# A change to a kernel

A Trainium2 kernel in raw Bass. Each change is traced through the code before it is run; then its result is given, and at the end why.

## The inputs

From the reference program:

~~~python
kernel_name = 'mk_pixart_seq_d2_seqx_r8_760e96'
~~~

The reference program's inputs, by name, type and shape:

~~~text
x: float32 [64, 128, 128]
cond_1024: float32 [64, 128]
ctx_1024: float32 [64, 77, 128]
mask_BxS2_bf1: bool [64, 77]
mask_SxS_bk0: bool [128, 128]
L0_xcond_adaLN_W: float32 [128, 1152]
L0_xcond_adaLN_b: float32 [1152]
L0_xcond_norm1_w: float32 [128]
L0_xcond_qkv_W: float32 [128, 384]
L0_xcond_attn_out_W: float32 [128, 128]
L0_xcond_normc_w: float32 [128]
L0_xcond_cq_W: float32 [128, 128]
L0_xcond_ck_W: float32 [128, 128]
L0_xcond_cv_W: float32 [128, 128]
L0_xcond_co_W: float32 [128, 128]
L0_xcond_norm2_w: float32 [128]
L0_xcond_mlp_W1: float32 [128, 512]
L0_xcond_mlp_b1: float32 [512]
L0_xcond_mlp_W2: float32 [512, 128]
L0_xcond_mlp_b2: float32 [128]
L1_xcond_Wq: float32 [128, 128]
L1_xcond_bq: float32 [128]
L1_xcond_Wkv: float32 [128, 256]
L1_xcond_bkv: float32 [256]
L1_xcond_Wp: float32 [128, 128]
L1_xcond_bp: float32 [128]
L1_xcond_Wss_q: float32 [128, 256]
L1_xcond_bss_q: float32 [256]
L1_xcond_Wss_kv: float32 [128, 256]
L1_xcond_bss_kv: float32 [256]
~~~

## The kernel

This version passes the check below. Parts that the changes do not touch are left out, as marked.

~~~python
from contextlib import ExitStack
import numpy as np
import concourse.bass as bass
from concourse import mybir
F32 = mybir.dt.float32
F32R = mybir.dt.float32r
BF16 = mybir.dt.bfloat16
U8 = mybir.dt.uint8
ALU = mybir.AluOpType
ACT = mybir.ActivationFunctionType
AX_X = mybir.AxisListType.X
B, S, D = 64, 128, 128
SC = 77
H, HD = 16, 8
G = 4
NG = B // G
NT, NC = G * S, G * SC
F = 4 * D
# ... lines 19 to 24 stand in the diff
NVEC = 25
def for_groups(eng, body):
    body(0, 0)
    with eng.Fori(0, (NG - 2) // 2) as t:
        body(2 * t + 1, 1)
        body(2 * t + 2, 0)
    body(NG - 1, 1)
class Core:
    pass
def is_first(i):
    return isinstance(i, int) and i == 0
def is_last(i):
    return isinstance(i, int) and i == NG - 1
def wait_past(eng, sem, value, i, behind=0):
    if isinstance(value, int) and value <= 0:
        return
    eng.wait_ge(sem, value)
def setup_phase(nc, c, ins, ctx):
    s = lambda n: ctx.enter_context(nc.semaphore(n))
    loads = s("su_loads")
    zeroed, eyed, ready = s("su_zeroed"), s("su_eyed"), s("su_ready")
    psum_full, cond_t, silu_e, silu_d, copied = (s("su_psum_full"), s("su_cond_t"), s("su_silu_e"),
                                                 s("su_silu_d"), s("su_copied"))
    made, masks, mask_ps = s("su_made"), s("su_masks"), s("su_mask_ps")
    steps = s("su_steps")
    n_loads = [0]
    vec = lambda name, n=0: c.vec[:, c.vec_row[name] + n:c.vec_row[name] + n + 1]
    with nc.Block() as block:
        @block.sync
        def _(sp):
            def load(dst, src):
                sp.dma_start(dst, src).then_inc(loads, 16)
                n_loads[0] += 16
# ... lines 58 to 70 stand in the diff
                n = ins[name].shape[0] // 128
                load(c.vec_rows[first:first + n, :], ins[name].rearrange("(c p) -> c p", p=128))
            load(c.cos[:], ins["cos"])
            load(c.sin[:], ins["sin"])
            load(c.mask8[:].bitcast(mybir.dt.int32), ins["mask_SxS_bk0"])
            load(c.key8[0:B, :], ins["mask_BxS2_bf1"])
        @block.gpsimd
        def _(pool):
            nc.gpsimd.memset(c.eye[:], 0.0).then_inc(zeroed, 1)
            nc.gpsimd.memset(c.pick[:], 0.0).then_inc(zeroed, 1)
# ... lines 81 to 91 stand in the diff
            v.memset(c.mean[:], 1.0 / D)
# ... lines 93 to 108 stand in the diff
            v.tensor_scalar(c.key_rows[0:B, :], c.key8[0:B, :], -1.0, BIG, ALU.add, ALU.mult)
            v.tensor_scalar(c.cosq[:], c.cos[:], SCALE, None, ALU.mult)
            v.tensor_scalar(c.sinq[:], c.sin[:], SCALE, None, ALU.mult).then_inc(ready, 1)
            dve.wait_ge(psum_full, 1)
            v.tensor_copy(c.vec[:], c.ps_pj[1][:, 0:NVEC]).then_inc(cond_t, 1)
            v.tensor_copy(c.cond_t[:, 0, :], c.ps_pj[0][:, 0:B]).then_inc(cond_t, 1)
            dve.wait_ge(silu_e, 1)
            v.tensor_scalar(c.cond_t[:, 1, :], c.cond_t[:, 1, :], 1.0, None, ALU.add).then_inc(silu_d, 1)
            dve.wait_ge(silu_d, 1)
            v.reciprocal(c.cond_t[:, 1, :], c.cond_t[:, 1, :]).then_inc(silu_d, 1)
            dve.wait_ge(silu_d, 2)
            v.tensor_tensor(c.cond_t[:, 1, :], c.cond_t[:, 0, :], c.cond_t[:, 1, :], ALU.mult).then_inc(silu_d, 1)
            dve.wait_ge(mask_ps, 1)
            v.tensor_copy(c.mask_t[:], c.ps_mt16[:, 0:S])
            v.tensor_copy(c.key_bias[0:SC, :], c.ps_mt16[0:SC, S:S + B])
            for m in range(13):
                dve.wait_ge(made, m + 1)
                bias = c.vec[:, m:m + 1]
                v.tensor_scalar(c.mod[:, m, :], c.ps_pj[m % 2][:, 0:B], bias, None, ALU.add).then_inc(copied, 1)
            dve.wait_ge(copied, 13)
            for n, m in enumerate((1, 4, 7)):
                v.tensor_scalar(c.mod[:, m, :], c.mod[:, m, :], 1.0, vec("L0_xcond_norm%s_w" % "1c2"[n]), ALU.add, ALU.mult)
            v.tensor_scalar(c.mod[:, 9, :], c.mod[:, 9, :], 1.0, None, ALU.add)
            v.tensor_scalar(c.mod[:, 11, :], c.mod[:, 11, :], 1.0, None, ALU.add)
            dve.wait_ge(made, 14)
            v.tensor_scalar(c.bp[:], c.ps_pj[1][:, 0:1], vec("L1_xcond_bp"), None, ALU.add).then_inc(ready, 1)
        @block.scalar
        def _(act):
            a = nc.scalar
            act.wait_ge(loads, n_loads[0])
            for x in range(2):
                src = c.wqkv[:, D * x:D * x + D].rearrange("p (h t e) -> p h t e", t=2, e=4)
                dst = c.wrot[:, x, :].rearrange("p (h t e) -> p h t e", t=2, e=4)
                for t in range(2):
                    a.activation(dst[:, :, t, :], src[:, :, 1 - t, :], ACT.Copy)
            act.wait_ge(cond_t, 2)
            a.activation(c.cond_t[:, 1, :], c.cond_t[:, 0, :], ACT.Exp, scale=-1.0).then_inc(silu_e, 1)
        @block.tensor
        def _(pe):
            t = nc.tensor
            pe.wait_ge(loads, n_loads[0])
            pe.wait_ge(ready, 1)
            t.transpose(c.ps_pj[1][:, 0:NVEC], c.vec_rows[:], c.eye[0:NVEC, 0:NVEC])
            t.transpose(c.ps_pj[0][:, 0:B], c.cond[:], c.eye[0:B, 0:B]).then_inc(psum_full, 1)
            t.transpose(c.ps_mt16[:, 0:S], c.mask_nat[:], c.eye_bf[:])
            t.transpose(c.ps_mt16[0:SC, S:2 * S], c.key_rows[:], c.eye_bf[:]).then_inc(mask_ps, 1)
            pe.wait_ge(cond_t, 2)
            for m in range(13):
                if m == 9:
                    pe.wait_ge(silu_d, 3)
                if m >= 2:
                    pe.wait_ge(copied, m - 1)
                w = c.ada_w[:, D * m:D * m + D] if m < 9 else c.wss[:, (m - 9) // 2, D * ((m - 9) % 2):D * ((m - 9) % 2) + D]
# ... lines 162 to 168 stand in the diff
    turned_x, turned_c, kept_x, kept_c = s("ld_turned_x"), s("ld_turned_c"), s("ld_kept_x"), s("ld_kept_c")
    with nc.Block() as block:
        @block.sync
        def _(sp):
            def body(i, par):
                if not is_first(i) and not (isinstance(i, int) and i < 2):
                    sp.wait_ge(turned_c, i - 1)
                sp.dma_start(c.in_x[:, par], x[bass.ds(G * i, G)].rearrange("b s d -> s b d")).then_inc(came[par], 16)
                sp.dma_start(c.in_c[0:SC, par], ctx_in[bass.ds(G * i, G)].rearrange("b s d -> s b d")).then_inc(came[par], 16)
            body(0, 0)
            body(1, 1)
            with sp.Fori(1, NG // 2) as t:
                body(2 * t, 0)
                body(2 * t + 1, 1)
        def pairs(eng, body):
            body(0, 0, 0)
            body(1, 1, 0)
            with eng.Fori(1, NG // 2) as t:
                body(2 * t, 0, t)
                body(2 * t + 1, 1, t)
        @block.tensor
        def _(pe):
            def body(i, par, t):
# ... lines 192 to 195 left out
                for b in range(G):
                    m = nc.tensor.transpose(c.ps_st[par][:, S * b:S * b + S], c.in_x[:, par, b, :], c.eye[:])
                m.then_inc(turned_x, 1)
                for b in range(G):
                    m = nc.tensor.transpose(c.ps_nat[par][:, SC * b:SC * b + SC], c.in_c[0:SC, par, b, :], c.eye[0:SC, 0:SC])
# ... lines 201 to 203 left out
        def _(dve):
            def body(i, par, t):
                dve.wait_ge(turned_x, i + 1)
                nc.vector.tensor_copy(c.xt[:, bass.ds(NT * i, NT)], c.ps_st[par][:]).then_inc(kept_x, 1)
            pairs(dve, body)
        @block.scalar
        def _(act):
            def body(i, par, t):
                act.wait_ge(turned_c, i + 1)
                nc.scalar.activation(c.ct[:, bass.ds(NC * i, NC)], c.ps_nat[par][:, 0:NC], ACT.Copy).then_inc(kept_c, 1)
            pairs(act, body)
def norm_phase(nc, c, name, src, dst, n, factor, shift, ctx):
# ... lines 216 to 219 left out
    with nc.Block() as block:
        @block.tensor
        def _(pe):
            def centre(i, par):
                if not (isinstance(i, int) and i < 2):
                    pe.wait_ge(normed, i - 1)
                nc.tensor.matmul(c.ps_st[par][:, 0:w], c.centre[:], src[:, bass.ds(w * i, w)], start=True, stop=True).then_inc(centred, 1)
            def body(i, par):
                if not is_last(i):
# ... lines 229 to 243 left out
                if not (isinstance(i, int) and i < 2):
                    act.wait_ge(inverted, i - 1)
                nc.scalar.activation(c.sd[:, par, 0:w], c.ps_nat[par][:, 0:w], ACT.Sqrt, bias=c.eps[:]).then_inc(rooted, 1)
            for_groups(act, body)
        @block.vector
        def _(dve):
            def body(i, par):
                dve.wait_ge(rooted, i + 1)
                nc.vector.reciprocal(c.rs[:, par, 0:w], c.sd[:, par, 0:w]).then_inc(inverted, 1)
                dve.wait_ge(inverted, i + 1)
                nc.vector.tensor_tensor(c.xn[:, par, 0:w], c.ps_st[par][:, 0:w], c.rs[:, par, 0:w], ALU.mult).then_inc(normed, 1)
                dve.wait_ge(normed, i + 1)
                for b in range(G):
                    nc.vector.tensor_scalar(dst[:, bass.ds(w * i + n * b, n)], c.xn[:, par, n * b:n * b + n],
                                            c.mod[:, factor, bass.ds(G * i + b, 1)], c.mod[:, shift, bass.ds(G * i + b, 1)],
                                            ALU.mult, ALU.add)
            for_groups(dve, body)
def attention_phase(nc, c, name, ctx, *, nk, kv_src, wq, wk, wv, wo, rotate=False, q_bias=None,
                    k_bias=None, pair_mask=False, key_mask=False, gate=None, out_bias=None):
    s = lambda x: ctx.enter_context(nc.semaphore(name + x))
    pj_full = s("_pj_full")
# ... lines 265 to 273 stand in the diff
    st_full, exped, pv_done = s("_st_full"), s("_exped"), s("_pv_done")
    inverted, out_ready = s("_inverted"), s("_out_ready")
    wo_full, added = s("_wo_full"), s("_added")
# ... lines 277 to 283 stand in the diff
    uses = ([("q", wq, 0), ("q", c.wrot[:, 0, :], 1), ("k", wk, 0), ("k", c.wrot[:, 1, :], 1)] if rotate
            else [("q", wq, 0), ("k", wk, 0)])
    with nc.Block() as block:
        @block.tensor
        def _(pe):
            t = nc.tensor
            def bank_free(i, u, par):
                v = u - 2
                if v >= 0:
                    group, use = i, v
                else:
                    group, use = i - 1, v + NP
                if small(group) and group < 0:
                    return
                if use < NV:
                    pe.wait_ge(pj_read_v, NV * group + use + 1)
                else:
                    pe.wait_ge(pj_read_a, group + 1)
            def project(i, par, u):
                bank = c.ps_pj[(par * NP + u) % 2]
                bank_free(i, u, par)
                if u < NV:
                    kind, w, _ = uses[u]
                    src, width = src_of[kind]
                    m = t.matmul(bank[:, 0:width], w, src[:, bass.ds(width * i, width)], start=True, stop=True)
                else:
                    pe.wait_ge(kv_here, i + 1)
                    for b in range(G):
                        m = t.matmul(bank[0:nk, D * b:D * b + D], c.kv_now[:, nk * b:nk * b + nk], wv,
                                     start=b == 0, stop=b == G - 1, skip_group_check=True)
                m.then_inc(pj_full, 1)
# ... lines 315 to 328 stand in the diff
                                 start=False, stop=True, skip_group_check=True)
                if key_mask:
                    m = t.matmul(kept, c.eye_bf[:, bass.ds(G * i + j, 1)].broadcast_to([128, S]),
                                 c.key_rows[:].unsqueeze(1).broadcast_to([128, 4, nk]),
# ... lines 333 to 352 stand in the diff
                if hh == 0:
                    pe.wait_ge(max_kept, step + 1)
                for g in range(4):
                    m = t.matmul(bank[0:nk, S * g:S * g + S], c.head_sel[rows, 4 * hh + g, 0:nk], c.mt[rows, j % 2, :],
                                 start=False, stop=g == 3, skip_group_check=True)
                m.then_inc(st_full, 1)
            def values(i, par, j, hh):
                step = G * i + j
                pe.wait_ge(exped, 4 * step + hh + 1)
                if hh == 0:
                    pe.wait_ge(pj_read_a, i + 1)
                for g in range(4):
                    out = c.ps_pomt[32 * g:32 * g + 32, :]
                    t.matmul(out[:, 0:S], c.vz[0:nk, par, j, g, 32 * hh:32 * hh + 32], c.p[0:nk, hh, S * g:S * g + S],
                             start=hh == 0, stop=hh == 3, skip_group_check=True)
                for g in range(4):
                    out = c.ps_pomt[32 * g:32 * g + 32, :]
                    m = t.matmul(out[:, S:2 * S], c.ones_z[0:nk, hh, :], c.p[0:nk, hh, S * g:S * g + S],
                                 start=False, stop=hh == 3, skip_group_check=True)
                m.then_inc(pv_done, 1)
            def project_out(i, par):
                pe.wait_ge(out_ready, G * i + G)
                if not (small(i) and i < 1):
                    pe.wait_ge(added, N_ADD * i)
                t.matmul(c.ps_wo[:], wo, c.ot[:, par, :], start=True, stop=True).then_inc(wo_full, 1)
            def body(i, par):
                for j in range(G):
                    if j < G - 1:
                        nxt = lambda hh, j=j: scores(i, par, j + 1, hh)
                    elif is_last(i):
# ... lines 383 to 389 stand in the diff
                    for u in todo:
                        project(i + 1, 1 - par, u)
                    scores_t(i, par, j, 0)
                    nxt(2)
                    scores_t(i, par, j, 1)
                    values(i, par, j, 0)
                    nxt(3)
                    scores_t(i, par, j, 2)
                    values(i, par, j, 1)
                    scores_t(i, par, j, 3)
                    values(i, par, j, 2)
                    if j == 0 and not is_first(i):
                        project_out(i - 1, 1 - par)
                    values(i, par, j, 3)
            for u in range(NP):
                project(0, 0, u)
            for hh in range(4):
                scores(0, 0, 0, hh)
            for_groups(pe, body)
            project_out(NG - 1, 1)
        @block.vector
        def _(dve):
            v = nc.vector
            def take(i, par, u):
                kind, _, half = uses[u]
                width = src_of[kind][1]
                x = 0 if kind == "q" else 1
                bank = c.ps_pj[(par * NP + u) % 2]
# ... lines 418 to 425 stand in the diff
                                    bank[:].rearrange("p (r n) -> p r n", n=64),
                                    table[:].unsqueeze(1).broadcast_to([128, 8, 64]), ALU.mult).then_inc(pj_read_v, 1)
                elif x == 0:
                    v.tensor_scalar(c.whole[:, x, 0:width], bank[:, 0:width], q_bias, SCALE, ALU.add, ALU.mult).then_inc(pj_read_v, 1)
                else:
                    v.tensor_scalar(c.whole[:, x, 0:width], bank[:, 0:width], k_bias, None, ALU.add).then_inc(pj_read_v, 1)
            def maxima(step, j):
# ... lines 433 to 449 stand in the diff
                v.reciprocal(c.rden[:], c.ps_pomt[:, S:2 * S]).then_inc(inverted, 1)
                dve.wait_ge(inverted, step + 1)
                if j == 0 and not (small(i) and i < 2):
                    dve.wait_ge(wo_full, i - 1)
                v.tensor_tensor(c.ot[:, par, S * j:S * j + S], c.ps_pomt[:, 0:S], c.rden[:], ALU.mult).then_inc(out_ready, 1)
            def add_out(i):
                dve.wait_ge(wo_full, i + 1)
                if gate is None:
                    xs = c.xt[:, bass.ds(NT * i, NT)]
                    v.scalar_tensor_tensor(out=xs, in0=c.ps_wo[:], scalar=out_bias, in1=xs, op0=ALU.add, op1=ALU.add).then_inc(added, 1)
                else:
                    for b in range(G):
                        xs = c.xt[:, bass.ds(NT * i + S * b, S)]
                        v.scalar_tensor_tensor(out=xs, in0=c.ps_wo[:, S * b:S * b + S], scalar=c.mod[:, gate, bass.ds(G * i + b, 1)],
# ... lines 464 to 472 stand in the diff
                        add_out(i - 1)
                    normalise(i, par, j)
                    if key_mask and j == 0 and not is_last(i):
                        v.tensor_copy(c.bias_now[0:nk, 1 - par, :], c.key_bias[0:nk, bass.ds(G * (i + 1), G)]).then_inc(biased, 1)
            if key_mask:
# ... lines 478 to 483 stand in the diff
        @block.scalar
        def _(act):
            a = nc.scalar
            def split_high(i, par, x):
# ... lines 488 to 509 stand in the diff
                if not (small(step) and step < 1):
                    act.wait_ge(pv_done, 4 * (step - 1) + hh + 1)
                if key_mask and j == 0 and hh == 0:
                    act.wait_ge(biased, i + 1)
                bias = c.bias_now[0:nk, par, j:j + 1] if key_mask else 0.0
                a.activation(c.p[0:nk, hh, :], c.ps_st[hh % 2][0:nk, :], ACT.Exp, bias=bias).then_inc(exped, 1)
            def body(i, par):
                for j in range(G):
                    keep_max(G * i + j, j)
                    exponentials(i, par, j, 0)
                    exponentials(i, par, j, 1)
                    if not is_last(i):
# ... lines 522 to 534 stand in the diff
        def _(pool):
            def body(i, par):
# ... lines 537 to 569 stand in the diff
        return i // 2
    return (i - par) // 2
def mlp_phase(nc, c, ctx):
    s = lambda x: ctx.enter_context(nc.semaphore("mlp" + x))
    up_full, gelued, down_full, gated, added = s("_up_full"), s("_gelued"), s("_down_full"), s("_gated"), s("_added")
    NF = F // 128
    with nc.Block() as block:
        @block.tensor
        def _(pe):
            banks = [c.ps_nat[0], c.ps_nat[1], c.ps_st[0], c.ps_st[1]]
            def up(i, f):
                if not (isinstance(i, int) and i < 1):
                    pe.wait_ge(gelued, NF * (i - 1) + f + 1)
                nc.tensor.matmul(banks[f][:], c.w1[:, 128 * f:128 * f + 128], c.ht[:, bass.ds(NT * i, NT)], start=True, stop=True).then_inc(up_full, 1)
            def body(i, par):
                if not (isinstance(i, int) and i < 2):
                    pe.wait_ge(gated, G * (i - 1))
                for f in range(NF):
                    if not is_last(i):
                        up(i + 1, f)
                    pe.wait_ge(gelued, NF * i + f + 1)
                    m = nc.tensor.matmul(c.ps_pj[par][:], c.w2[:, f, :], c.hid[par][f], start=f == 0, stop=f == NF - 1)
# ... lines 592 to 596 left out
        def _(act):
            banks = [c.ps_nat[0], c.ps_nat[1], c.ps_st[0], c.ps_st[1]]
            def body(i, par):
                if not (isinstance(i, int) and i < 2):
                    act.wait_ge(down_full, i - 1)
                for f in range(NF):
                    act.wait_ge(up_full, NF * i + f + 1)
                    nc.scalar.activation(c.hid[par][f], banks[f][:], ACT.Gelu_apprx_tanh, bias=c.vec[:, c.vec_row["L0_xcond_mlp_b1"] + f:c.vec_row["L0_xcond_mlp_b1"] + f + 1]).then_inc(gelued, 1)
            for_groups(act, body)
        @block.vector
        def _(dve):
            def body(i, par):
# ... lines 609 to 611 left out
                for b in range(G):
                    nc.vector.tensor_scalar(c.xn[:, par, S * b:S * b + S], c.ps_pj[par][:, S * b:S * b + S], c.vec[:, c.vec_row["L0_xcond_mlp_b2"]:c.vec_row["L0_xcond_mlp_b2"] + 1],
# ... lines 614 to 616 left out
        def _(pool):
            def body(i, par):
                pool.wait_ge(gated, G * (i + 1))
                xs = c.xt[:, bass.ds(NT * i, NT)]
                nc.gpsimd.tensor_tensor(xs, xs, c.xn[:, par, :], ALU.add).then_inc(added, 1)
            for_groups(pool, body)
def store_phase(nc, c, out, ctx):
    s = lambda x: ctx.enter_context(nc.semaphore("out" + x))
    fetched, turned, copied = s("_fetched"), s("_turned"), s("_copied")
    stored = [s("_stored0"), s("_stored1")]
    with nc.Block() as block:
        @block.scalar
        def _(act):
            def body(i, par):
                if not (isinstance(i, int) and i < 2):
                    act.wait_ge(turned, i - 1)
                nc.scalar.activation(c.ot[:, par, :], c.xt[:, bass.ds(NT * i, NT)], ACT.Copy).then_inc(fetched, 1)
            for_groups(act, body)
        @block.tensor
        def _(pe):
            def body(i, par):
                pe.wait_ge(fetched, i + 1)
                if not (isinstance(i, int) and i < 2):
                    pe.wait_ge(copied, i - 1)
                for b in range(G):
                    m = nc.tensor.transpose(c.ps_st[par][:, S * b:S * b + S], c.ot[:, par, S * b:S * b + S], c.eye[:])
# ... lines 643 to 645 left out
        def _(dve):
            def body(i, par):
                dve.wait_ge(turned, i + 1)
                if not (isinstance(i, int) and i < 2):
                    dve.wait_ge(stored[par], 16 * pair_no(i, par))
                nc.vector.tensor_copy(c.in_x[:, par].rearrange("p b d -> p (b d)"), c.ps_st[par][:]).then_inc(copied, 1)
            for_groups(dve, body)
        @block.sync
        def _(sp):
            def body(i, par):
                sp.wait_ge(copied, i + 1)
                sp.dma_start(out[bass.ds(G * i, G)].rearrange("b s d -> s b d"), c.in_x[:, par]).then_inc(stored[par], 16)
            for_groups(sp, body)
            sp.wait_ge(stored[0], 16 * NG // 2)
            sp.wait_ge(stored[1], 16 * NG // 2)
def two_layers(nc, ins, out):
    with ExitStack() as ctx:
        c = Core()
        def sb(name, shape, dt=F32):
            return ctx.enter_context(nc.sbuf_tensor(name, shape, dt))
        c.xt = sb("xt", [D, B * S])
        c.ht = sb("ht", [D, B * S])
        c.ct = sb("ct", [D, B * SC])
        c.wqkv = sb("wqkv", [D, 3 * D])
        c.wrot = sb("wrot", [D, 2, D])
        c.w0 = sb("w0", [D, 5, D])
        c.w1 = sb("w1", [D, F])
        c.w2 = sb("w2", [128, F // 128, D])
        c.wq = sb("wq", [D, D])
        c.wkv = sb("wkv", [D, 2 * D])
        c.wp = sb("wp", [D, D])
        c.vec = sb("vec", [128, NVEC])
        c.bp = sb("bp", [128, 1])
        c.cos = sb("cos", [128, 64])
        c.sin = sb("sin", [128, 64])
        c.cosq = sb("cosq", [128, 64])
        c.sinq = sb("sinq", [128, 64])
        c.mask8 = sb("mask8", [S, S], U8)
        c.key8 = sb("key8", [128, SC], U8)
        c.mask_nat = sb("mask_nat", [S, S], BF16)
        c.mask_t = sb("mask_t", [S, S], BF16)
        c.key_bias = sb("key_bias", [128, B])
        c.bias_now = sb("bias_now", [128, 2, G])
# ... lines 689 to 697 stand in the diff
        c.ones_z = sb("ones_z", [128, 4, 32])
# ... lines 699 to 714 stand in the diff
                 [c.whole[:, 0], c.whole[:, 1], c.p[:, 2], c.p[:, 3]]]
        c.sq, c.sd, c.rs, c.xn = c.part[:, 0], c.part[:, 1], c.whole[:], c.p[:, 0:2]
        c.in_x = c.p[:, 0:2].rearrange("p a (b d) -> p a b d", d=D)
# ... lines 718 to 723 stand in the diff
        ps = lambda name, dt=F32: ctx.enter_context(nc.psum_tensor(name, [128, 512], dt))
        c.vec_row = VEC_ROW
        c.ps_nat = [ps("ps_nat0"), ps("ps_nat1")]
        c.ps_st = [ps("ps_st0"), ps("ps_st1")]
        c.ps_pj = [ps("ps_pj0"), ps("ps_pj1")]
        c.ps_pomt = ps("ps_pomt")
        c.ps_wo = ps("ps_wo")
        c.ps_mt16 = c.ps_wo[:].bitcast(BF16)
        setup_phase(nc, c, ins, ctx)
        load_phase(nc, c, ins["x"], ins["ctx_1024"], ctx)
        norm_phase(nc, c, "n1", c.xt, c.ht, S, 1, 0, ctx)
        attention_phase(nc, c, "sa", ctx, nk=S, kv_src=c.ht, wq=c.wqkv[:, 0:D], wk=c.wqkv[:, D:2 * D], wv=c.wqkv[:, 2 * D:3 * D],
                        wo=c.w0[:, 0, :], rotate=True, pair_mask=True, gate=2)
        norm_phase(nc, c, "n2", c.xt, c.ht, S, 4, 3, ctx)
        attention_phase(nc, c, "ca", ctx, nk=SC, kv_src=c.ct, wq=c.w0[:, 1, :], wk=c.w0[:, 2, :], wv=c.w0[:, 3, :], wo=c.w0[:, 4, :],
                        q_bias=0.0, k_bias=0.0, key_mask=True, gate=5)
        norm_phase(nc, c, "n3", c.xt, c.ht, S, 7, 6, ctx)
        mlp_phase(nc, c, ctx)
        norm_phase(nc, c, "n4", c.xt, c.ht, S, 9, 10, ctx)
        norm_phase(nc, c, "n5", c.ct, c.ct, SC, 11, 12, ctx)
        attention_phase(nc, c, "xa", ctx, nk=SC, kv_src=c.ct, wq=c.wq[:], wk=c.wkv[:, 0:D], wv=c.wkv[:, D:2 * D], wo=c.wp[:],
                        q_bias=c.vec[:, VEC_ROW["L1_xcond_bq"]:VEC_ROW["L1_xcond_bq"] + 1],
                        k_bias=c.vec[:, VEC_ROW["L1_xcond_bkv"]:VEC_ROW["L1_xcond_bkv"] + 1], out_bias=c.bp[:, 0:1])
        store_phase(nc, c, out, ctx)
def rope_tables():
    n = 64
    inv = 1.0 / 10000.0 ** (np.arange(0, HD, 2, dtype=np.float32) / HD)
# ... lines 751 to 753 left out
    sin[:, :HD // 2] *= -1
    return np.ascontiguousarray(np.tile(cos.T, (H, 1))), np.ascontiguousarray(np.tile(sin.T, (H, 1)))
_INS = ["x", "cond_1024", "ctx_1024", "mask_BxS2_bf1", "mask_SxS_bk0"] + ["L0_xcond_" + n for n in (
    "adaLN_W", "adaLN_b", "norm1_w", "qkv_W", "attn_out_W", "normc_w", "cq_W", "ck_W", "cv_W", "co_W", "norm2_w",
    "mlp_W1", "mlp_b1", "mlp_W2", "mlp_b2")] + ["L1_xcond_" + n for n in (
        "Wq", "bq", "Wkv", "bkv", "Wp", "bp", "Wss_q", "bss_q", "Wss_kv", "bss_kv")]
def kernel(**inputs):
# ... lines 761 to 775 left out
    out = nc.dram_tensor("out_0_dram", (B, S, D), F32, kind="ExternalOutput").ap()
# ... lines 777 to 779 left out
~~~

## The check

Each version is built for the chip and then run in the instruction-level simulator with its race detector on. The run must end, and the outputs must be finite and agree with the reference within bounds. A version can fail by a data race, a semaphore race, a deadlock, NaN or inf, wrong values, a read of memory that it has not written, or a refusal by the build. The simulator fills memory that was never written with NaN and refuses most reads of bytes that still belong to an earlier tile.

## Change 1, to the kernel above

~~~diff
--- before.py
+++ after.py
@@ -19,6 +19,10 @@
 EPS = 1e-5
 SCALE = 1.0 / float(np.sqrt(HD))
 BIG = 2.0 ** 126
+HIGH = ((0, 1, 2), (0, 3, 5))
+MID = ((3, 4), (1, 4))
+LOW = (5, 2)
+SLOTS = 8
 VEC_ROW = {"L0_xcond_adaLN_b": 0, "L1_xcond_bss_q": 9, "L1_xcond_bss_kv": 11, "L0_xcond_norm1_w": 13,
            "L0_xcond_normc_w": 14, "L0_xcond_norm2_w": 15, "L0_xcond_mlp_b2": 16, "L1_xcond_bq": 17, "L1_xcond_bp": 18,
            "L0_xcond_mlp_b1": 19, "L1_xcond_bkv": 23}
@@ -58,13 +62,18 @@
             load(c.cond[:], ins["cond_1024"])
             load(c.ada_w[:], ins["L0_xcond_adaLN_W"])
             load(c.wqkv[:], ins["L0_xcond_qkv_W"])
-            for n, name in enumerate(("attn_out_W", "cq_W", "ck_W", "cv_W", "co_W")):
-                load(c.w0[:, n, :], ins["L0_xcond_" + name])
+            for n, name in enumerate(("cq_W", "ck_W", "cv_W")):
+                load(c.w0[:, n + 1, :], ins["L0_xcond_" + name])
             load(c.w1[:], ins["L0_xcond_mlp_W1"])
             load(c.w2[:], ins["L0_xcond_mlp_W2"].rearrange("(f p) n -> p f n", p=128))
             load(c.wq[:], ins["L1_xcond_Wq"])
             load(c.wkv[:], ins["L1_xcond_Wkv"])
-            load(c.wp[:], ins["L1_xcond_Wp"])
+            load(c.wp_in[:], ins["L1_xcond_Wp"])
+            for dst, name in ((c.w0[:, 0, :], "L0_xcond_attn_out_W"), (c.w0[:, 4, :], "L0_xcond_co_W"), (c.wp[:], "L1_xcond_Wp")):
+                rows = ins[name].rearrange("(cc g e) n -> cc g e n", cc=2, g=4)
+                for g in range(4):
+                    for cc in range(2):
+                        load(dst[32 * g + 16 * cc:32 * g + 16 * cc + 16, :], rows[cc, g])
             load(c.wss[:, 0, :], ins["L1_xcond_Wss_q"])
             load(c.wss[:, 1, :], ins["L1_xcond_Wss_kv"])
             for name, first in c.vec_row.items():
@@ -81,11 +90,11 @@
             pool.wait_ge(zeroed, 2)
             nc.gpsimd.affine_select(out=c.eye[:], in_=c.eye[:], compare_op=ALU.not_equal, fill=1.0,
                                     base=0, pattern=[[-1, 128]], channel_multiplier=1).then_inc(eyed, 1)
-            for a in range(8):
+            for n, a in enumerate((0, 1, 2, 4, 5, 6)):
                 nc.gpsimd.affine_select(out=c.pick[:], in_=c.pick[:], compare_op=ALU.not_equal,
                                         fill=1.0, base=-16 * a, pattern=[[-1, 16]],
                                         channel_multiplier=1).then_inc(eyed, 1)
-                pool.wait_ge(eyed, a + 2)
+                pool.wait_ge(eyed, n + 2)
         @block.vector
         def _(dve):
             v = nc.vector
@@ -93,16 +102,15 @@
             v.memset(c.key_rows[:], 0.0)
             v.memset(c.eps[:], EPS)
             v.memset(c.vz[:], 0.0)
-            v.memset(c.hl_q[:, 3, :].bitcast(F32), 0.0)
-            v.memset(c.hl_k[:, 3, :].bitcast(F32), 0.0)
+            v.memset(c.parts[:], 0.0)
+            v.memset(c.nm[:], 0.0)
             v.memset(c.ones_z[:], 0.0).then_inc(steps, 1)
             dve.wait_ge(steps, 1)
             for hh in range(4):
                 v.memset(c.ones_z[:, hh, HD * hh:HD * hh + HD], 1.0)
-            dve.wait_ge(eyed, 9)
+            dve.wait_ge(eyed, 7)
             v.tensor_scalar(c.centre[:], c.eye[:], -1.0 / D, None, ALU.add)
             v.tensor_copy(c.eye_bf[:], c.eye[:])
-            v.tensor_copy(c.eye_r[:], c.eye[:])
             v.tensor_copy(c.head_sel[:], c.pick[:].unsqueeze(2).broadcast_to([128, H, S]))
             dve.wait_ge(loads, n_loads[0])
             v.tensor_scalar(c.mask_nat[:], c.mask8[:], -1.0, BIG, ALU.add, ALU.mult).then_inc(masks, 1)
@@ -162,7 +170,7 @@
                 t.matmul(c.ps_pj[m % 2][:, 0:B], w, c.cond_t[:, 0 if m < 9 else 1, :],
                          start=True, stop=True).then_inc(made, 1)
             pe.wait_ge(copied, 12)
-            t.matmul(c.ps_pj[1][:, 0:1], c.wp[:], vec("L1_xcond_bkv", 1), start=True, stop=True).then_inc(made, 1)
+            t.matmul(c.ps_pj[1][:, 0:1], c.wp_in[:], vec("L1_xcond_bkv", 1), start=True, stop=True).then_inc(made, 1)
 def load_phase(nc, c, x, ctx_in, ctx):
     s = lambda n: ctx.enter_context(nc.semaphore(n))
     came = [s("ld_came0"), s("ld_came1")]
@@ -265,9 +273,11 @@
     pj_read_v = s("_pj_read_v")
     pj_read_a = s("_pj_read_a")
     turned = s("_turned")
+    high, mid = s("_high"), s("_mid")
+    rest, low = s("_rest"), s("_low")
+    doubled = s("_doubled")
     biased = s("_biased")
     kv_here = s("_kv_here")
-    high, low = s("_high"), s("_low")
     stacked = [s("_stacked0"), s("_stacked1")]
     nat_full, maxed = s("_nat_full"), s("_maxed")
     max_split, max_turned, max_kept = s("_max_split"), s("_max_turned"), s("_max_kept")
@@ -277,7 +287,9 @@
     NV = 4 if rotate else 2
     NP = NV + 1
     wk_cols = G * nk
-    pitch = nk + nk % 2
+    pitch = nk
+    half = lambda hh: slice(64 * (hh % 2), 64 * (hh % 2) + 64)
+    pair = lambda hh, g: 4 * (hh // 2) + g
     N_ADD = G if gate is not None else 1
     small = lambda i: isinstance(i, int)
     src_of = {"q": (c.ht, NT), "k": (kv_src, wk_cols), "v": (kv_src, wk_cols)}
@@ -315,14 +327,14 @@
             def scores(i, par, j, hh):
                 step = G * i + j
                 if j == 0 and hh == 0:
-                    pe.wait_ge(stacked[par], 128 * ((i - par) // 2 + 1) if small(i) else 128 * (pair_no(i, par) + 1))
+                    pe.wait_ge(stacked[par], 256 * (pair_no(i, par) + 1))
                 if not (small(step) and 4 * step + hh < 2):
                     pe.wait_ge(maxed, 4 * step + hh - 1)
                 bank = c.ps_nat[hh % 2]
                 kept = bank[:, 0:4 * pitch].rearrange("p (g k) -> p g k", g=4)[:, :, 0:nk]
                 for g in range(4):
-                    m = t.matmul(bank[:, pitch * g:pitch * g + pitch], c.qst[32 * hh:32 * hh + 32, par, g, S * j:S * j + S],
-                                 c.kst[32 * hh:32 * hh + 32, par, g, nk * j:nk * j + pitch],
+                    m = t.matmul(bank[:, pitch * g:pitch * g + pitch], c.qst[half(hh), par, pair(hh, g), S * j:S * j + S],
+                                 c.kst[half(hh), par, pair(hh, g), nk * j:nk * j + pitch],
                                  start=g == 0, stop=g == 3, skip_group_check=True)
                 if pair_mask:
                     m = t.matmul(kept, c.eye_bf[:], c.mask_nat[:].unsqueeze(1).broadcast_to([128, 4, nk]),
@@ -333,20 +345,20 @@
                                  start=False, stop=True, skip_group_check=True)
                 m.then_inc(nat_full, 1)
             def turn_max(step):
-                pe.wait_ge(max_split, 2 * step + 2)
+                pe.wait_ge(max_split, 4 * step + 4)
                 if not (small(step) and step < 1):
                     pe.wait_ge(max_kept, step)
                     pe.wait_ge(out_ready, step)
-                t.transpose(c.ps_pomt[:, 256:384].bitcast(F32R), c.nm[:], c.eye_r[:]).then_inc(max_turned, 1)
+                t.transpose(c.ps_pomt[:, 256:320].bitcast(BF16), c.nm[:], c.eye_bf[:]).then_inc(max_turned, 1)
             def scores_t(i, par, j, hh):
                 step = G * i + j
                 if not (small(step) and 4 * step + hh < 2):
                     pe.wait_ge(exped, 4 * step + hh - 1)
                 bank = c.ps_st[hh % 2]
-                rows = slice(32 * hh, 32 * hh + 32)
+                rows = half(hh)
                 for g in range(4):
-                    t.matmul(bank[0:nk, S * g:S * g + S], c.kst[rows, par, g, nk * j:nk * j + nk],
-                             c.qst[rows, par, g, S * j:S * j + S], start=g == 0, stop=False, skip_group_check=True)
+                    t.matmul(bank[0:nk, S * g:S * g + S], c.kst[rows, par, pair(hh, g), nk * j:nk * j + nk],
+                             c.qst[rows, par, pair(hh, g), S * j:S * j + S], start=g == 0, stop=False, skip_group_check=True)
                 if pair_mask:
                     t.matmul(bank[0:nk, :], c.eye_bf[:], c.mask_t[:].unsqueeze(1).broadcast_to([128, 4, S]),
                              start=False, stop=False, skip_group_check=True)
@@ -383,7 +395,7 @@
                         nxt = lambda hh: None
                     else:
                         nxt = lambda hh: scores(i + 1, 1 - par, 0, hh)
-                    todo = [] if is_last(i) else {0: range(0, NV // 2), 1: range(NV // 2, NV), 2: range(NV, NP), 3: ()}[j]
+                    todo = [] if is_last(i) else {0: range(0, NV), 1: range(NV, NP), 2: (), 3: ()}[j]
                     nxt(0)
                     nxt(1)
                     turn_max(G * i + j)
@@ -418,8 +430,6 @@
                 dve.wait_ge(pj_full, NP * i + u + 1)
                 if not (small(i) and i < 1):
                     dve.wait_ge(turned if rotate else low, 2 * (i - 1) + x + 1)
-                    if not rotate:
-                        dve.wait_ge(high, 2 * (i - 1) + x + 1)
                 if rotate:
                     table = ((c.cosq, c.sinq), (c.cos, c.sin))[x][half]
                     v.tensor_tensor(c.part[:, x, half, :].rearrange("p (r n) -> p r n", n=64),
@@ -433,17 +443,27 @@
                 for hh in range(4):
                     dve.wait_ge(nat_full, 4 * step + hh + 1)
                     if hh == 0 and not (small(step) and step < 1):
-                        dve.wait_ge(max_split, 2 * step)
+                        dve.wait_ge(max_split, 4 * step)
                     v.tensor_reduce(c.negmax[:, 4 * hh:4 * hh + 4], c.ps_nat[hh % 2][:, 0:4 * pitch].rearrange("p (g k) -> p g k", g=4)[:, :, 0:nk],
                                     AX_X, ALU.max, negate=True).then_inc(maxed, 1)
                 dve.wait_ge(maxed, 4 * step + 4)
                 if not (small(step) and step < 1):
                     dve.wait_ge(max_turned, step)
-                nm = c.nm[:].rearrange("p (r t h) -> p r t h", r=4, t=2)
-                neg = c.negmax[:].unsqueeze(1).broadcast_to([128, 4, H])
-                v.tensor_copy(nm[:, :, 0, :], neg).then_inc(max_split, 1)
-                dve.wait_ge(max_split, 2 * step + 1)
-                v.tensor_tensor(nm[:, :, 1, :], neg, nm[:, :, 0, :].bitcast(F32), ALU.subtract).then_inc(max_split, 1)
+                nm = c.nm[:].rearrange("p (r t h) -> p r t h", r=2, t=4)
+                twice = lambda ap: ap.unsqueeze(1).broadcast_to([128, 2, H])
+                v.tensor_copy(nm[:, :, 0, :], twice(c.negmax[:])).then_inc(max_split, 1)
+                dve.wait_ge(max_split, 4 * step + 1)
+                v.tensor_tensor(c.negrest[:], c.negmax[:], nm[:, 0, 0, :], ALU.subtract).then_inc(max_split, 1)
+                dve.wait_ge(max_split, 4 * step + 2)
+                v.tensor_copy(nm[:, :, 1, :], twice(c.negrest[:])).then_inc(max_split, 1)
+                dve.wait_ge(max_split, 4 * step + 3)
+                v.tensor_tensor(nm[:, :, 2, :], twice(c.negrest[:]), nm[:, :, 1, :], ALU.subtract).then_inc(max_split, 1)
+            def double(i, x, which):
+                width = NT if x == 0 else wk_cols
+                slots = (HIGH if which == 0 else MID)[x]
+                dve.wait_ge(high if which == 0 else mid, 2 * i + x + 1)
+                for to in slots[1:]:
+                    v.tensor_copy(c.parts[:, x, to, 0:width], c.parts[:, x, slots[0], 0:width]).then_inc(doubled, 1)
             def normalise(i, par, j):
                 step = G * i + j
                 dve.wait_ge(pv_done, 4 * step + 4)
@@ -464,9 +484,12 @@
                                                in1=xs, op0=ALU.mult, op1=ALU.add).then_inc(added, 1)
             def body(i, par):
                 for j in range(G):
-                    todo = [] if is_last(i) else {0: range(0, NV // 2), 1: range(NV // 2, NV), 2: (), 3: ()}[j]
-                    for u in todo:
-                        take(i + 1, 1 - par, u)
+                    if j == 0 and not is_last(i):
+                        for u in range(NV):
+                            take(i + 1, 1 - par, u)
+                    if j in (1, 2) and not is_last(i):
+                        double(i + 1, 0, j - 1)
+                        double(i + 1, 1, j - 1)
                     if not (is_last(i) and j == G - 1):
                         maxima(G * i + j + 1, j + 1)
                     if j == 0 and not is_first(i):
@@ -478,6 +501,9 @@
                 v.tensor_copy(c.bias_now[0:nk, 0, :], c.key_bias[0:nk, 0:G]).then_inc(biased, 1)
             for u in range(NV):
                 take(0, 0, u)
+            for which in range(2):
+                for x in range(2):
+                    double(0, x, which)
             maxima(0, 0)
             for_groups(dve, body)
             add_out(NG - 1)
@@ -488,22 +514,26 @@
                 width = NT if x == 0 else wk_cols
                 act.wait_ge(turned if rotate else pj_read_v, 2 * i + x + 1)
                 if not (small(i) and i < 1):
-                    act.wait_ge(stacked[1 - par], 128 * pair_no(i - 1, 1 - par) + 64 * x + 64)
-                out = c.hl_q[:, 0:2, :] if x == 0 else c.hl_k[:, 0:4:2, 0:width]
-                a.activation(out, c.whole[:, x, 0:width].unsqueeze(1).broadcast_to([128, 2, width]), ACT.Copy).then_inc(high, 1)
+                    act.wait_ge(stacked[1 - par], 256 * pair_no(i - 1, 1 - par) + 128 * x + 128)
+                a.activation(c.parts[:, x, HIGH[x][0], 0:width], c.whole[:, x, 0:width], ACT.Copy).then_inc(high, 1)
+            def split_mid(i, x):
+                width = NT if x == 0 else wk_cols
+                act.wait_ge(rest, 2 * i + x + 1)
+                a.activation(c.parts[:, x, MID[x][0], 0:width], c.whole[:, x, 0:width], ACT.Copy).then_inc(mid, 1)
             def take_values(i, par):
                 act.wait_ge(pj_full, NP * i + NP)
                 if not (small(i) and i < 2):
                     act.wait_ge(pv_done, 16 * (i - 1))
-                for b in range(G):
-                    m = a.activation(c.vz[0:nk, par, b].rearrange("p g (hh e) -> p g hh e", e=40)[:, :, :, 0:HD],
-                                     c.ps_pj[(par * NP + NV) % 2][0:nk, D * b:D * b + D].rearrange("p (g hh d) -> p g hh d", g=4, hh=4), ACT.Copy)
+                for hh in range(4):
+                    src = c.ps_pj[(par * NP + NV) % 2][0:nk, :].rearrange("p (b t f) -> p b t f", b=G, t=H // 2)
+                    m = a.activation(c.vz[0:nk, par, :, :, 40 * hh:40 * hh + HD],
+                                     src[:, :, pair(hh, 0):pair(hh, 0) + 4, HD * (hh % 2):HD * (hh % 2) + HD], ACT.Copy)
                 m.then_inc(pj_read_a, 1)
             def keep_max(step, j):
                 act.wait_ge(max_turned, step + 1)
                 if not (small(step) and step < 2):
                     act.wait_ge(st_full, 4 * (step - 1))
-                a.activation(c.mt[:, j % 2, :], c.ps_pomt[:, 256:384], ACT.Copy).then_inc(max_kept, 1)
+                a.activation(c.mt[:, j % 2, :], c.ps_pomt[:, 256:320].bitcast(BF16), ACT.Copy).then_inc(max_kept, 1)
             def exponentials(i, par, j, hh):
                 step = G * i + j
                 act.wait_ge(st_full, 4 * step + hh + 1)
@@ -522,13 +552,18 @@
                         if j == 0:
                             split_high(i + 1, 1 - par, 0)
                         if j == 1:
-                            split_high(i + 1, 1 - par, 1)
+                            split_mid(i + 1, 0)
+                            split_mid(i + 1, 1)
                         if j == 2:
                             take_values(i + 1, 1 - par)
                     exponentials(i, par, j, 2)
                     exponentials(i, par, j, 3)
+                    if j == 0 and not is_last(i):
+                        split_high(i + 1, 1 - par, 1)
             split_high(0, 0, 0)
             split_high(0, 0, 1)
+            split_mid(0, 0)
+            split_mid(0, 1)
             take_values(0, 0)
             for_groups(act, body)
         @block.gpsimd
@@ -537,33 +572,38 @@
                 if not (small(i) and i < 1):
                     pool.wait_ge(pj_full, NP * i)
                 nc.gpsimd.tensor_copy(c.kv_now[:, 0:wk_cols], kv_src[:, bass.ds(wk_cols * i, wk_cols)]).then_inc(kv_here, 1)
-                for x in range(2):
-                    width = NT if x == 0 else wk_cols
-                    if rotate:
+                if rotate:
+                    for x in range(2):
                         pool.wait_ge(pj_read_v, NV * i + 2 * x + 2)
                         if not (small(i) and i < 1):
-                            pool.wait_ge(high, 2 * (i - 1) + x + 1)
                             pool.wait_ge(low, 2 * (i - 1) + x + 1)
                         nc.gpsimd.tensor_tensor(c.whole[:, x, :], c.part[:, x, 0, :], c.part[:, x, 1, :], ALU.add).then_inc(turned, 1)
+                for x in range(2):
+                    w = slice(0, NT if x == 0 else wk_cols)
                     pool.wait_ge(high, 2 * i + x + 1)
-                    hl = c.hl_q if x == 0 else c.hl_k
-                    nc.gpsimd.tensor_tensor(hl[:, 2 - x, 0:width], c.whole[:, x, 0:width], hl[:, 0, 0:width].bitcast(F32), ALU.subtract).then_inc(low, 1)
+                    nc.gpsimd.tensor_tensor(c.whole[:, x, w], c.whole[:, x, w], c.parts[:, x, HIGH[x][0], w], ALU.subtract).then_inc(rest, 1)
+                for x in range(2):
+                    w = slice(0, NT if x == 0 else wk_cols)
+                    pool.wait_ge(mid, 2 * i + x + 1)
+                    nc.gpsimd.tensor_tensor(c.parts[:, x, LOW[x], w], c.whole[:, x, w], c.parts[:, x, MID[x][0], w], ALU.subtract).then_inc(low, 1)
             for_groups(pool, body)
         @block.sync
         def _(sp):
             def body(i, par):
                 number = (lambda v: v) if small(i) else sp.snap
                 split = [number(2 * i + 1), number(2 * i + 2)]
+                copied = number(6 * i + 6)
                 used = number(16 * (i - 1))
                 for x in range(2):
                     width = NT if x == 0 else wk_cols
-                    hl, st = (c.hl_q, c.qst) if x == 0 else (c.hl_k, c.kst)
-                    if x == 0 and not (small(i) and i < 2):
-                        sp.wait_ge(st_full, used)
+                    st = c.qst if x == 0 else c.kst
+                    if x == 0:
+                        if not (small(i) and i < 2):
+                            sp.wait_ge(st_full, used)
+                        sp.wait_ge(doubled, copied)
                     sp.wait_ge(low, split[x])
-                    sp.wait_ge(high, split[x])
-                    for g in range(4):
-                        sp.dma_start(st[:, par, g, 0:width].bitcast(F32), hl[32 * g:32 * g + 32, :, 0:width].bitcast(F32)).then_inc(stacked[par], 16)
+                    for t in range(H // 2):
+                        sp.dma_start(st[:, par, t, 0:width], c.parts[16 * t:16 * t + 16, x, :, 0:width]).then_inc(stacked[par], 16)
             for_groups(sp, body)
 def pair_no(i, par):
     if isinstance(i, int):
@@ -689,9 +729,8 @@
         c.key_rows = sb("key_rows", [128, SC], BF16)
         c.eye = sb("eye", [128, 128])
         c.eye_bf = sb("eye_bf", [128, 128], BF16)
-        c.eye_r = sb("eye_r", [128, 128], F32R)
         c.pick = sb("pick", [128, H])
-        c.head_sel = sb("head_sel", [128, H, S], F32R)
+        c.head_sel = sb("head_sel", [128, H, S], BF16)
         c.mean = sb("mean", [D, D])
         c.centre = sb("centre", [D, D])
         c.eps = sb("eps", [128, 1])
@@ -699,16 +738,16 @@
         c.mod = sb("mod", [D, 13, B])
         c.part = sb("part", [D, 2, 2, NT])
         c.whole = sb("whole", [D, 2, NT])
-        c.hl_q = sb("hl_q", [D, 4, NT], F32R)
-        c.hl_k = sb("hl_k", [D, 4, NT], F32R)
-        c.qst = sb("qst", [128, 2, 4, NT], F32R)
-        c.kst = sb("kst", [128, 2, 4, NT], F32R)
+        c.parts = sb("parts", [D, 2, SLOTS, NT], BF16)
+        c.qst = sb("qst", [128, 2, H // 2, NT], BF16)
+        c.kst = sb("kst", [128, 2, H // 2, NT], BF16)
         c.vz = sb("vz", [128, 2, G, 4, 160])
         c.p = sb("p", [128, 4, NT])
         c.kv_now = sb("kv_now", [D, NT])
         c.negmax = sb("negmax", [S, H])
-        c.nm = sb("nm", [S, 128], F32R)
-        c.mt = sb("mt", [128, 2, S], F32R)
+        c.nm = sb("nm", [S, 128], BF16)
+        c.negrest = sb("negrest", [S, H])
+        c.mt = sb("mt", [128, 2, S], BF16)
         c.rden = sb("rden", [D, S])
         c.ot = sb("ot", [D, 2, NT])
         c.hid = [[c.part[:, 0, 0], c.part[:, 0, 1], c.part[:, 1, 0], c.part[:, 1, 1]],
@@ -718,6 +757,7 @@
         c.in_c = c.p[:, 2:4].rearrange("p a (b d) -> p a b d", d=D)
         c.ada_w = c.ht[:, 0:9 * D]
         c.wss = c.ht[:, 9 * D:13 * D].rearrange("p (a n) -> p a n", a=2)
+        c.wp_in = c.ht[:, 16 * D:17 * D]
         c.cond = c.ht[0:B, 17 * D:18 * D]
         c.cond_t = c.ht[:, 18 * D:19 * D].rearrange("p (a b) -> p a b", a=2)
         c.vec_rows = c.ht[0:NVEC, 19 * D:20 * D]
~~~

### Trace

1. The diff in order.
 - Constants: HIGH, MID, LOW, SLOTS.
 - Setup loads: w0 slots 1, 2, 3 whole; slots 0, 4 and wp in 16-row pieces; new `c.wp_in`.
 - Pick: six selects on `eyed`.
 - Memsets of `parts`, `nm`; `eye_r` gone; `wp_in` used for bp.
 - Semaphores mid, rest, doubled; `pitch = nk`; `half`, `pair`.
 - PE: stacked target 256, 64-row operands, max_split 4 per step, bf16 transpose in ps_pomt 256:320, all q/k projections at j=0 and V at j=1.
 - DVE: three-part maxima, `double`, moved takes, one wait removed.
 - ACT: split_high, split_mid, take_values, keep_max.
 - Pool: rest and low passes. SP: 16 DMAs per group.
 - Tensors resized to bf16; `wp_in` placed in ht.

2. Do the slots form the right product? q slots 0..5 hold hi, hi, hi, mid, mid, low. k slots hold hi, mid, low, hi, mid, hi. The products are hh, hm, hl, mh, mm, lh; the dropped terms are near 2^-27. Slots 6 and 7 must be zero: `v.memset(c.parts[:], 0.0)` writes them, and HIGH, MID and LOW never name them. The printed aliases (hid, sq, sd, xn, in_x) do not touch parts.

3. Head mapping. DMA t moves `c.parts[16 * t:16 * t + 16, x, :, 0:width]`, [16, 8, w], into [128, w]: row 8p+slot. Features p=0..7 (head 2t) fill rows 0..63, and head 2t+1 fills 64..127. `half(hh)` with `pair(hh, g)` gives head 8(hh//2)+2g+hh%2. For hh=3, g=1 that is head 11: t=5, rows 64..127, consistent. The destination's dim 0 steps one partition. Its later dim stays in the row, as the Trainium skill's DMA page requires.

4. Values and output weights. take_values reads t = pair(hh,0).. and f = 8(hh%2).., the same head, into vz column 40hh. values slices 32hh..32hh+32, so ot's row is 32g+8hh+e. The weight piece puts feature 64cc+16g+e at row 32g+16cc+e. Head 11, feature 88, has cc=1, g=1, e=8: row 56; 32+24+0=56. They agree. Both activation patterns have three free dimensions.

5. bp needs the unpermuted matrix, since vec holds bkv in natural order. `c.wp_in` is ht columns 16D..17D, between wss (ends 13D) and cond (starts 17D). The load counts in n_loads, PE waits for the total, and DVE's `made, 14` precedes the last setup write, before any norm overwrites ht.

6. Maxima selection. nm column is 64r+16t+h; its transpose has that row. pick has ones where p-16a=h for a in 0,1,2,4,5,6, exactly t=0,1,2 in both halves; t=3 is zero in nm by memset and in pick. `eyed` reaches 1+6=7, and the last pool wait is 5+2=7. head_sel column 4hh+g matches negmax column 4hh+g, which holds that same mapped head. A masked maximum of 2^126 is exact in the high part, leaving zero rests.

7. Maxima waits. Step 0: increments 1..4, with waits for 1, 2, 3 before the dependent ops; PE waits 4. Step 1: the first reduce waits 4, so negmax and negrest are free; the nm copy waits max_turned 1. Step 63: ends at 256. Does negrest's rewrite race its last reader? That reader is increment 4*step, already waited.

8. The transpose. Input nm bf16, identity eye_bf bf16, output 64 fp32 words as 128 bf16: even count, 4-byte start. The skill's PSUM page warns that a 2-byte transpose clears the bank's written bits, which could break the open sums in ps_pomt. turn_max(step) waits `out_ready, step`, so step-1's sums are finished and read, and step's values come later and begin with start at hh=0. ACT's read precedes scores_t's max matmul through max_kept, hence precedes exped and values. No bank conflict there.

9. Row tiles: the PSUM page also warns of different row tiles writing one bank. hh and bank have the same parity, so ps_nat[0] and ps_st[0] receive rows 0..63 only, and bank 1 rows 64..127, beside full-height mask matmuls that overlap either. Odd pitch 77 gives 2-byte-aligned bf16 operands; j=3 ends at 308.

10. Chain for parts, x=0, group 0: split_high gives high 1; pool subtracts in whole, rest 1; split_mid waits rest 1, mid 1; pool low waits mid 1, low 1. DVE doubles: 2+2 for high, 1+1 for mid, total 6; SP waits `6 * i + 6` = 6. Group 15 waits 96 = 16*6. Pool's use of its own earlier whole write is ordered through ACT's high or mid, so the skill's GPSIMD warning about unordered cores is met.

11. The removed `high` wait in take: does something still read whole? low(i-1,x) follows mid, which follows rest, which follows high. Both ACT reads and the pool reads are finished, so the remaining low wait covers them. Pool's rotated write waits the same low.

12. Reuse of parts. split_high waits 256*pair+128x+128 on a semaphore shared by x=0 and x=1 DMAs. The DMA page says partial counts can be filled by later DMAs. Could ACT overwrite q slots early? split_high(i+1,0) follows exponentials(i,par,0,0), which waits st_full; PE raised that after waiting the full 256*(pair_no+1) for group i. All sixteen DMAs have therefore landed before ACT arrives. Those DMAs waited for doubled and low, so DVE and pool readers are finished too. DVE and pool writes follow high.

13. qst/kst: group i waits st_full 16(i-1), the end of group i-2, same par. Stacked gains 16*16=256 per group; group 15 wants 8*256=2048, from eight groups. The register case i=2t+1 gives pair t, and the next group with par 0 gives t+1.

14. Deadlock, middle body i=5. PE j=0: project(6,0..3) alternates with the takes DVE issues first; u=1 needs pj_read_a 6, given in body 4. Pool then makes turned 13, 14; ACT split_high(6,0) sits before exp 2 and needs only turned 13. After exp 3 comes split_high(6,1). DVE at j=1 waits high 13, 14, both reached. ACT j=1 split_mid waits rest 13, 14, needing only pool and high. DVE j=2 waits mid 13, 14. SP gets doubled 42 and low, and PE needs stacked at j=3. PE's V projection at j=1 needs kv_here 7, issued by pool body 6 before its waits. ACT take_values at j=2 needs pj_full 35. No cycle. Prologue: DVE takes, ACT high high mid mid, pool between; it closes. Body 15 has nothing for a next group.

15. Legality and space. The new mixed fp32/bf16 operands on DVE and Pool are in SBUF; the score matmul pairs are bf16 with bf16. In take, the tuple name `half` is local and hides nothing needed there. Norm lines left out could name eye_r, but nothing printed does.

16. Weighing: layouts, counts and orders close. The riskiest new access is ACT rewriting parts under the stacking DMAs, closed by `pe.wait_ge(stacked[par], 256 * (pair_no(i, par) + 1))` through st_full. The forecast is a pass, with remaining doubt on builder checks.

Verdict before the run: it passes the check (chance of passing: 84 in 100).

### Result

The version passed the check.

## Why change 1 passed

A near version produced NaN or inf:

~~~text
NonfiniteError: dt.float32@ps_st0_set:[[512, 128], [1, 512]]_acted has 48 nonfinite elements, 0.0732421875%
~~~

From that version to this one:

~~~diff
--- before.py
+++ after.py
@@ -291,5 +291,4 @@
     half = lambda hh: slice(64 * (hh % 2), 64 * (hh % 2) + 64)
     pair = lambda hh, g: 4 * (hh // 2) + g
-    head = lambda hh, g: 2 * pair(hh, g) + hh % 2
     N_ADD = G if gate is not None else 1
     small = lambda i: isinstance(i, int)
@@ -367,5 +366,5 @@
                     pe.wait_ge(max_kept, step + 1)
                 for g in range(4):
-                    m = t.matmul(bank[0:nk, S * g:S * g + S], c.head_sel[rows, head(hh, g), 0:nk], c.mt[rows, j % 2, :],
+                    m = t.matmul(bank[0:nk, S * g:S * g + S], c.head_sel[rows, 4 * hh + g, 0:nk], c.mt[rows, j % 2, :],
                                  start=False, stop=g == 3, skip_group_check=True)
                 m.then_inc(st_full, 1)
~~~

The change moves each score tile to the head given by `pair(hh, g)` and `half(hh)`. The easiest break is the column that picks the maximum to subtract.

`maxima` writes `c.negmax[:, 4 * hh:4 * hh + 4]` in the order in which tiles are scored, so column 4hh+g already belongs to tile (hh, g), whatever head it holds. Those 16 columns keep that order in `nm` and in the rows of `mt`, where each value is only split into three bf16 parts. `scores_t` must therefore select with `c.head_sel[rows, 4 * hh + g, 0:nk]`, as this version does.

The near version selected `head(hh, g)`, the true head number. That equals 4hh+g in only 4 of 16 cases: (0,0), (1,3), (2,0) and (3,3). For hh=0, g=1 it took column 2, the maximum of tile (0,2). With another head's maximum subtracted, the exponent is no longer bounded by zero, so `ACT.Exp` can overflow.

The message names `ps_st0` and `acted`, with 48 nonfinite elements of 65,536. That bank serves hh 0 and 2, where six of the eight tiles took a wrong column. It is likely the Exp read of that bank, since the message names no instruction. The rule comes from the code: selection must use the order in which the maxima were stored.

The trace in hindsight. Step 6 decided it: "head_sel column 4hh+g matches negmax column 4hh+g". It did not work out what a head-numbered column would do.

Two statements in step 14 are false. "issued by pool body 6 before its waits": `pool.wait_ge(pj_full, NP * i)` stands before the copy and needs 30, which group 5's V projection supplies in body 4. "needs only turned 13": `split_high(6, 0, 0)`, the call for group 6 and x=0, also waits on `stacked[1]` for 256*2+128 = 640, which step 12 covers. Neither makes a cycle.

The simulator pass settles step 16's doubt on builder checks and step 15's on left-out uses of `eye_r`. It settles nothing about the chip.

To carry over. When a change remaps which head a score tile holds, check that every per-head statistic is read back by the index under which it was stored, here 4hh+g, and not by the head number.
